# Transformer layer with cross-attention, gated causal attention and feed-forward part

A Trainium2 kernel in raw Bass, and a series of changes to it. Each change is traced through the code, then its result is given.

The kernel handles 128 batch items in 16 groups of 8, and every engine walks an (i, b) loop with its own share of the work. The per-item cross-attention runs in step n, while the projections, the gated attention and the feed-forward part of neighbouring groups fill the gaps, as the tables FILL1, FILL2, ENDING and BEGINNING list them. Those filler products go through four PSUM banks in rotation: `bank_table` gives each tile a bank and a use count, `bank_filled` tells the reader that the tile is complete, and `bank_drained` lets the Tensor engine use the bank again. Named semaphores such as `hat_ready`, `ob_ready` and `dec_ready` order the SBUF buffers between the engines. The residual sums live in two buffers, `x12[g % 2]`, and the final result goes through `ob` to the store.

## The inputs

The reference program's inputs, by name, type and shape:

~~~text
x: float32 [128, 32, 256]
ctx_768: float32 [128, 257, 192]
L0_xattn_Wq: float32 [256, 512]
L0_xattn_Wk: float32 [192, 512]
L0_xattn_Wv: float32 [192, 512]
L0_xattn_Wo: float32 [512, 256]
L0_xattn_bo: float32 [256]
L0_attn_ln_g: float32 [256]
L0_attn_ln_b: float32 [256]
L0_attn_Wx: float32 [256, 256]
L0_attn_Ww: float32 [256, 256]
L0_attn_bw: float32 [256]
L0_attn_Wk: float32 [256, 256]
L0_attn_Wv: float32 [256, 256]
L0_attn_Wr: float32 [256, 256]
L0_attn_Wo: float32 [256, 256]
L0_ffn_U1: float32 [256, 64]
L0_ffn_V1: float32 [64, 1024]
L0_ffn_b1: float32 [1024]
L0_ffn_U2: float32 [1024, 64]
L0_ffn_V2: float32 [64, 256]
L0_ffn_b2: float32 [256]
~~~

## The kernel

This version passes the check below. Parts that the changes do not touch are left out, as marked.

~~~python
from contextlib import ExitStack
import concourse.bass as bass
import concourse.mybir as mybir
import numpy as np
F32 = mybir.dt.float32
F32R = mybir.dt.float32r
U8 = mybir.dt.uint8
ACT = mybir.ActivationFunctionType
ALU = mybir.AluOpType
AX = mybir.AxisListType
B, S, D = 128, 32, 256
L, C = 257, 192
H, DH = 8, 64
INNER = H * DH
F, R = 1024, 64
G = 8
NG = B // G
T = G * S
P = 128
LP = L + 1
LT = 2
SCALE = DH ** -0.5
EPS = 1e-5
A_MIN = 2.0 ** -25
BLK = 8
NB = S // BLK
RING = 3
BANKS = 4
PREP, HERE, POST, FFN, END = 1, 0, -1, -2, -3
FILL1 = [["Sq", "Qf", "WV"], ["O2"], [], ["Qa0"], ["Qa1"], ["Qb"], [], ["Sp", "H0", "H2"]]
FILL2 = [[], ["Y3", "Y1", "XT"], ["Y2", "XT2", "q0", "q2"], ["z", "q1", "q3", "XT3"], ["k"], ["r"], ["Pf", "v"],
         ["TP"]]
NEXT, OLD, OLDER = NG - 1, NG - 2, NG - 3
ENDING = {(NG, 0): [("Sq", OLD), ("WV", NEXT), ("Qf", OLDER)], (NG, 1): [("O2", OLD), ("Y3", OLDER), ("Y1", NEXT)],
          (NG, 2): [("Y2", OLD), ("XT2", NEXT)], (NG, 3): [("z", NEXT)], (NG, 4): [("k", NEXT), ("XT3", OLD)],
          (NG, 5): [("r", NEXT), ("Pf", OLD)], (NG, 6): [("v", NEXT), ("H0", OLD)],
          (NG, 7): [("H2", OLD), ("Qf", OLD), ("Sp", NEXT)],
          (NG + 1, 0): [("Sq", NEXT), ("Y3", OLD), ("O2", NEXT)], (NG + 1, 2): [("Y2", NEXT)],
          (NG + 1, 3): [("XT3", NEXT)], (NG + 1, 4): [("Pf", NEXT)], (NG + 1, 5): [("H0", NEXT)],
          (NG + 1, 7): [("H2", NEXT), ("Qf", NEXT), ("Y3", NEXT)]}
BEGINNING = {1: ["XT"], 2: ["q0", "q2", "q1", "q3"], 3: ["Qa0"], 5: ["Qa1"], 6: ["Qb"]}
BUSY = {("Y2", OLD): 4, ("XT2", NEXT): 5, ("H2", OLD): 2, ("Y3", OLD): 1, ("O2", NEXT): 3, ("Y2", NEXT): 9,
        ("XT3", NEXT): 1, ("Pf", NEXT): 1, ("H2", NEXT): 3, ("Qf", NEXT): 1}
TILES = {"WV": ["WV0", "WV1"]}
for pair in ("H0 H1", "H2 H3"):
    TILES[pair.split()[0]] = pair.split()
TILES.update({n: [n + "e", n + "o"] for n in ("Qa0", "Qa1", "Qb")})
TILES.update({"Sp": ["S0", "S1"], "Sq": ["S2", "S3"]})
SHIFT = {"XT": PREP, "TP": HERE}
SHIFT.update({f"q{p}": PREP for p in range(4)})
SHIFT.update({n: PREP for n in ("Qa0", "Qa1", "Qb")})
SHIFT.update({n: POST for n in "WV Y1 XT2 z k r v Sp".split()})
SHIFT.update({n: FFN for n in "Sq O2 Y2 XT3 Pf H0 H2".split()})
SHIFT.update({n: END for n in ("Qf", "Y3")})
FIRST, LAST = -1, NG + 1
def fills(i, b):
    parts = []
    if i >= NG:
        return [ENDING.get((i, b), []), []]
    if i == FIRST:
        return [[(n, 0) for n in BEGINNING.get(b, [])], []]
    for table in (FILL1, FILL2):
        part = [(n, i + SHIFT[n]) for n in table[b] if 0 <= i + SHIFT[n] < NG]
        parts.append(part)
    if i == 0 and b == 2:
        parts[0].append(("VT", 0))
    if i == 0 and b == 4:
        parts[1].append(("WZ", 0))
    return parts
def bank_table():
    table = {}
    for i in range(FIRST, LAST + 1):
        for b in range(G):
            for part in fills(i, b):
                for name, g in part:
                    for n in TILES.get(name, [name]):
                        k = len(table)
                        table[n, g] = (k % BANKS, k // BANKS + 1)
    return table
BANK = bank_table()
HATS = 7
DECAYS = 5
class Chain:
    def __init__(self, engine, sem):
        self.engine, self.sem, self.k = engine, sem, 0
    def sign(self, instruction):
        instruction.then_inc(self.sem, 1)
        self.k += 1
        return self.k
    def need(self, k):
        self.engine.wait_ge(self.sem, k)
    def link(self, instruction):
        self.need(self.sign(instruction))
def build(nc, a, out):
    with ExitStack() as ctx:
        def sb(name, shape, dt=F32):
            return ctx.enter_context(nc.sbuf_tensor(name, shape, dt))
        def ps(name, shape):
            return ctx.enter_context(nc.psum_tensor(name, shape, F32))
        def sem(name):
            return ctx.enter_context(nc.semaphore(name))
# ... lines 102 to 174 left out
        scratch = nc.dram_tensor("tail_values", [B, INNER], F32, kind="Internal").ap()
        SMALL = [(mask_raw, a["mask"]), (bw_raw, a["bw"]), (head[:], a["head"]), (same[:], a["same"]),
                 (diag[:], a["diag"]), (vecs[:, 0:2], a["ln_g"]), (vecs[:, 2:4], a["ln_b"]),
                 (vecs[:, 6:14], a["b1"])]
        WEIGHTS = [(wv_w[:], a["wv"]), (tail_t, a["ctx_tail"]), (bo[:], a["bo"]), (wo_raw, a["wo"].rearrange("p c d -> p (c d)")),
# ... lines 180 to 182 left out
        W_S, W_B = 16 * len(SMALL), 16 * len(WEIGHTS)
        block = ctx.enter_context(nc.Block())
        @block.sync
        def _(sp):
            def load_t(n):
                if n >= RING:
                    sp.wait_ge(s["scores_ready"], 2 * (n - RING + 1))
                sp.dma_start(raw_t[n % RING][:], ctxt_v[n]).then_inc(ctxt_in[n % RING], 16)
            def load_n(n):
                if n >= RING:
                    sp.wait_ge(s["acc_ready"], 3 * (n - RING + 1))
                sp.dma_start(raw_n[n % RING][:], ctxn_v[n]).then_inc(ctxn_in[n % RING], 16)
            def load_x(g):
                if g > 0:
                    sp.wait_ge(s["xn0_ready"], g)
                sp.dma_start(xin[:], x_v[g]).then_inc(x_in, 16)
            def load_xb(g):
                if g > 0:
                    bank, k = BANK["Y1", g - 1]
                    sp.wait_ge(bank_drained[bank], k)
                sp.dma_start(xb[:], x_v[g]).then_inc(xb_in, 16)
# ... lines 204 to 215 left out
            def store(g):
                bank, k = BANK["Y3", g]
                sp.wait_ge(bank_drained[bank], k)
                sp.dma_start(out_v[g], ob[:]).then_inc(out_done, 16)
            load_x(0)
            sp.dma_start(ident[:], a["ident"]).then_inc(id_in, 16)
# ... lines 222 to 230 left out
            for i in range(0, LAST + 2):
                for b in range(G):
# ... lines 233 to 241 left out
                    if n + RING < B:
                        load_t(n + RING)
                        load_n(n + RING)
            sp.wait_ge(out_done, 16 * NG)
        @block.tensor
        def _(pe):
            mm = nc.tensor.matmul
            def tile(name, g):
                bank, k = BANK[name, g]
                if k > 1:
                    pe.wait_ge(bank_drained[bank], k - 1)
                return gb[bank]
            def done(name, g, last):
                last.then_inc(bank_filled[BANK[name, g][0]], 1)
            def drained(name, g):
                bank, k = BANK[name, g]
                pe.wait_ge(bank_drained[bank], k)
            def terms(out_, factors):
                products = [(w, x) for (w_h, w_l), (x_h, x_l) in factors
                            for w, x in ((w_h, x_h), (w_l, x_h), (w_h, x_l))]
                for k, (w, x) in enumerate(products):
                    last = mm(out_, w, x, start=k == 0, stop=k == len(products) - 1)
                return last
            def turn(name, g):
                x_, ready = {"XT": (xn0, "xn0_ready"), "XT2": (xn1, "xn1_ready"), "XT3": (xn2, "xn2_ready")}[name]
                out_ = tile(name, g)
                pe.wait_ge(s[ready], g + 1)
                for t in range(2):
                    for c in range(2):
                        last = nc.tensor.transpose(out_[:, c, t * P:(t + 1) * P], x_[:, t, c * P:(c + 1) * P],
                                                   ident[:])
                done(name, g, last)
            def q(p, g):
                out_ = tile(f"q{p}", g)
                drained("XT", g)
                if g == 0 and p == 0:
                    pe.wait_ge(s["wq_ready"], 1)
                p_ = slice(p * P, (p + 1) * P)
                last = terms(out_[:, 0], [((wq_h[:, c, p_], wq_l[:, c, p_]), (xt1_h[:, c], xt1_l[:, c]))
                                          for c in range(2)])
                done(f"q{p}", g, last)
# ... lines 283 to 294 left out
            def qk_rest(g):
                even, odd = tile("Qbe", g), tile("Qbo", g)
                for j in range(2):
                    for k in range(2):
                        p, half = j + 2 * k, slice(64 * k, 64 * k + 64)
                        last_even = mm(even[half, j], wk[0:64, p, P:C], qs[0:64, p], start=True, stop=True)
                        last_odd = mm(odd[half, j], wk[64:128, p, P:C], qs[64:128, p], start=True, stop=True)
                done("Qbe", g, last_even)
                done("Qbo", g, last_odd)
# ... lines 304 to 317 left out
            def turn_probs(n):
                pe.wait_ge(s["probs_ready"], n + 1)
                if n > 0:
                    pe.wait_ge(s["ptev_ready"], n)
                for r in range(2):
                    for t in range(LT):
                        last = nc.tensor.transpose(ptp[:, t, r * P:(r + 1) * P],
                                                   probs[n % 2][:, r, t * P:(t + 1) * P], ident[:])
                last.then_inc(s["pt_ready"], 1)
# ... lines 327 to 340 left out
            def tail_values():
                out_ = tile("VT", 0)
                pe.wait_ge(wb_in, W_B)
                flat = out_[:].rearrange("p c t -> p (c t)")
                mm(flat, tail_t[:, 0], wv_w[:, 0].rearrange("p h d -> p (h d)"), start=True, stop=False)
                last = mm(flat, tail_t[0:64, 1], wv_w[0:64, 1].rearrange("p h d -> p (h d)"), start=False, stop=True)
                done("VT", 0, last)
            def wz_product():
                out_ = tile("WZ", 0)
                pe.wait_ge(wb_in, W_B)
                for i in range(2):
                    for j in range(2):
                        last = mm(out_[:, i], wxt_raw[:, j, i * P:(i + 1) * P], ww_raw[:, j], start=j == 0,
                                  stop=j == 1)
                done("WZ", 0, last)
            def turn_tails(g):
                out_ = tile("TP", g)
                pe.wait_ge(s["ptm_ready"], (g + 1) * G)
                for r in range(2):
                    last = mm(out_[:, 0, 0:S], ptm[g % 2][:, r].rearrange("p a b h -> p (a b h)"), diag[:],
                              start=r == 0, stop=r == 1)
                done("TP", g, last)
# ... lines 363 to 365 left out
                def head(h, w, x_, start=False, stop=False):
                    return mm(out_[h // 4][64 * (h % 2):64 * (h % 2) + 64, h % 4 // 2], w, x_, start=start, stop=stop)
# ... lines 368 to 404 left out
            def v(g):
                out_ = tile("v", g)
                for t in range(2):
                    t_ = slice(t * P, (t + 1) * P)
                    last = terms(out_[:, t], [((xt2_h[:, c, t_], xt2_l[:, c, t_]), (w2_h[:, 1, c], w2_l[:, 1, c]))
                                              for c in range(2)])
                done("v", g, last)
            def s_tiles(c, g):
                even, odd = tile(f"S{2 * c}", g), tile(f"S{2 * c + 1}", g)
                pe.wait_ge(s["hat_ready"], HATS * (g + 1))
                pe.wait_ge(s["rhat_ready"], 2 * (g + 1))
                for t in range(2):
# ... lines 417 to 427 left out
            def o2_(g):
                out_ = tile("O2", g)
                drained("S3", g)
                drained("v", g)
                for j in range(8):
                    t, h = j // 4, j % 4
                    r0 = 64 * (h % 2)
                    last = mm(out_[r0:r0 + 64, h // 2, t * P:(t + 1) * P], vt[:, t, h * 64:(h + 1) * 64], s2[:, j],
                              start=True, stop=True)
                done("O2", g, last)
            def y2(g):
                out_ = tile("Y2", g)
                drained("O2", g)
                for t in range(2):
                    t_ = slice(t * P, (t + 1) * P)
                    last = terms(out_[:, t], [((o2_h[:, c, t_], o2_l[:, c, t_]), (wo2_h[:, c], wo2_l[:, c]))
                                              for c in range(2)])
                done("Y2", g, last)
            def pf_(g):
                out_ = tile("Pf", g)
                drained("XT3", g)
                for c in range(2):
                    last = mm(out_[:, 0], u1[:, c], xt3[:, c], start=c == 0, stop=c == 1)
                done("Pf", g, last)
            def hidden(i, g):
                even, odd = tile(f"H{i}", g), tile(f"H{i + 1}", g)
                drained("Pf", g)
                for c in range(2):
                    f = (2 * i + 2 * c) * P
                    last_even = mm(even[:, c], v1[0:64, f:f + P], pf[0:64], start=True, stop=True)
                    last_odd = mm(odd[:, c], v1[64:128, f + P:f + 2 * P], pf[64:128], start=True, stop=True)
                done(f"H{i}", g, last_even)
                done(f"H{i + 1}", g, last_odd)
            def qf_(g):
                out_ = tile("Qf", g)
                drained("H3", g)
                for c in range(8):
                    r0 = 64 * (c % 2)
                    last = mm(out_[r0:r0 + 64, 0], u2[:, c], hid[:, c], start=c < 2, stop=c > 5)
                done("Qf", g, last)
            def y3(g):
                out_ = tile("Y3", g)
                drained("Qf", g)
                for t in range(2):
                    last = mm(out_[:, t], qf[:, t * P:(t + 1) * P], v2[:], start=True, stop=True)
                done("Y3", g, last)
            steps = {"WV": wv, "Y1": y1, "v": v, "O2": o2_, "Y2": y2, "Pf": pf_, "Qf": qf_, "Y3": y3,
                     "TP": turn_tails, "VT": lambda g: tail_values(), "WZ": lambda g: wz_product()}
            for n in ("XT", "XT2", "XT3"):
                steps[n] = lambda g, n=n: turn(n, g)
            for n in "zkr":
                steps[n] = lambda g, n=n: project(n, g)
            for i in range(4):
                steps[f"q{i}"] = lambda g, i=i: q(i, g)
            steps["Sp"], steps["Sq"] = lambda g: s_tiles(0, g), lambda g: s_tiles(1, g)
            for j in range(2):
                steps[f"Qa{j}"] = lambda g, j=j: qk_wide(j, g)
            steps["Qb"] = qk_rest
            for i in (0, 2):
                steps[f"H{i}"] = lambda g, i=i: hidden(i, g)
            def stay_busy(count):
                pe.wait_ge(s["exp_ready"], 2 * B)
                for k in range(count):
                    mm(scores[:, 0, 0:256], ident[:], v1[:, 0:256], start=True, stop=True)
# ... lines 492 to 509 left out
        def _(act):
            go = nc.scalar.activation
            def wait_tile(name, g):
                bank, k = BANK[name, g]
                act.wait_ge(bank_filled[bank], k)
                return gb[bank]
            def drain(name, g, last):
                last.then_inc(bank_drained[BANK[name, g][0]], 1)
            def exps(n):
                act.wait_ge(s["nmax_ready"], n + 1)
                if n > 1:
                    act.wait_ge(s["ptm_ready"], n - 1)
                for r in range(2):
                    go(probs[n % 2][:, r, 0:L], scores[:, r, 0:L], ACT.Exp, bias=nmax[:, r:r + 1],
                       accum_out=rsum[:, r:r + 1]).then_inc(s["exp_ready"], 1)
            def pt_out(n):
                act.wait_ge(s["pt_ready"], n + 1)
                go(pt[:], ptp[:], ACT.Copy).then_inc(s["ptev_ready"], 1)
            def pc_out(n):
                act.wait_ge(s["acc_ready"], 3 * n + 3)
                b = n % G
                go(pc[:, :, b * S:(b + 1) * S],
                   acc[:].rearrange("p c (h s) -> p (c h) s", h=H)[:, 0:H + H // 2], ACT.Copy)\
                    .then_inc(s["pc_ready"], 1)
            def step(name, g):
                if name in ("Y1", "Y2", "Y3", "TP") or name[0] == "S":
                    return
                for n in TILES.get(name, [name]):
                    t = wait_tile(n, g)
                    if n == "XT":
                        go(xt1_h[:], t[:], ACT.Copy).then_inc(s["xt1_h_ready"], 1)
                    elif n == "XT2":
                        for c in range(2):
                            last = go(xt2[:, c], t[:, c], ACT.Identity, scale=vecs[:, c:c + 1],
                                      bias=vecs[:, 2 + c:3 + c])
                        drain(n, g, last)
                        bank, k = BANK["XT2", g]
                        act.wait_ge(bank_drained[bank], k)
                        go(xt2_h[:], xt2[:], ACT.Copy).then_inc(s["xt2_h_ready"], 1)
                    elif n == "XT3":
                        drain(n, g, go(xt3[:], t[:], ACT.Copy))
                    elif n[0] == "q":
                        drain(n, g, go(qs[:, int(n[1])], t[:, 0], ACT.Copy, scale=SCALE))
                    elif n[:2] in ("Qa", "Qb"):
                        of_batch = "p k (b s) -> p k b s"
                        if n[1] == "a":
                            h = 2 * int(n[2]) + (n[3] == "o")
                            to = qk[g % 2][:, :, 0:256].rearrange("p b (k h s) -> p k h b s", k=2, s=S)[:, :, h]
                        else:
                            to = qk[g % 2][:, :, 256:384].rearrange("p b (j o s) -> p o j b s", o=2, s=S)                                [:, int(n[2] == "o")]
                        drain(n, g, go(to, t[:].rearrange(of_batch, b=G), ACT.Copy))
                    elif n[:2] == "WV":
                        go(o_h[:, 2 * int(n[2]):2 * int(n[2]) + 2], t[:], ACT.Copy).then_inc(s["o_h_ready"], 1)
                    elif n == "VT":
                        drain(n, g, go(vt_all, t[:].rearrange("p c t -> p (c t)"), ACT.Copy))
                    elif n == "WZ":
                        go(wz_h[:], t[:], ACT.Copy).then_inc(s["wz_h_ready"], 1)
                    elif n == "z":
                        for c in range(2):
                            last = go(at[:, c], t[:, c], ACT.Tanh, scale=0.5, bias=vecs[:, 4 + c:5 + c])
                        last.then_inc(s["tanh_ready"], 1)
                        act.wait_ge(s["tanh_ready"], g + 1)
                        drain(n, g, go(at[:], at[:], ACT.Copy, scale=-0.5, bias=0.5))
                    elif n == "r":
                        drain(n, g, go(rt_[:], t[:], ACT.Tanh, scale=0.5))
                    elif n == "k":
                        drain(n, g, go(kt[:], t[:], ACT.Copy))
                    elif n == "v":
                        drain(n, g, go(vt[:], t[:], ACT.Copy))
                    elif n == "O2":
                        go(o2_h[:], t[:], ACT.Copy).then_inc(s["o2_h_ready"], 1)
                    elif n == "Pf":
                        drain(n, g, go(pf[:], t[:, 0], ACT.Copy))
                    elif n[0] == "H":
                        i = int(n[1])
                        for c in range(2):
                            f = 4 * (i // 2) + 2 * c + i % 2
                            last = go(hid[:, f], t[:, c], ACT.Gelu_apprx_tanh, bias=vecs[:, 6 + f:7 + f])
                        drain(n, g, last)
                    elif n == "Qf":
                        drain(n, g, go(qf[:], t[:, 0], ACT.Copy))
            act.dma_start(wq_raw, a["wq"].rearrange("p c d -> p (c d)")).then_inc(wq_in, 16)
            for dst, src in SMALL:
                act.dma_start(dst, src).then_inc(small_in, 16)
            act.wait_ge(s["half_ready"], 1)
            go(warm[:], half[:], ACT.Exp)
            act.wait_ge(s["xn0_ready"], 1)
            act.dma_start(xin[:], x_v[1]).then_inc(x_in, 16)
            for i in range(FIRST, LAST + 1):
                for b in range(G):
                    n = i * G + b
                    before, behind = fills(i, b)
                    if i == 1 and b == 0:
                        act.wait_ge(s["small_ready"], 1)
                    if i == 0 and b == 3:
                        act.wait_ge(s["weights_ready"], 1)
                    if 0 <= n < B:
                        pt_out(n)
                    if 0 <= n + 1 < B:
                        exps(n + 1)
                    for name, g in before:
                        step(name, g)
                    if i == 0 and b == 3:
                        bank, k = BANK["VT", 0]
                        act.wait_ge(bank_drained[bank], k)
                        act.dma_start(scratch, vt_all).then_inc(vt_out, 16)
                    if 0 <= n < B:
                        pc_out(n)
                    for name, g in behind:
                        step(name, g)
        @block.vector
        def _(dve):
            v_ = nc.vector
            chain = Chain(dve, s["dve_chain"])
            link, sign, need = chain.link, chain.sign, chain.need
            marks = {}
            def wait_tile(name, g):
                bank, k = BANK[name, g]
                dve.wait_ge(bank_filled[bank], k)
                return gb[bank]
            def drain(name, g, last):
                last.then_inc(bank_drained[BANK[name, g][0]], 1)
            def drained(name, g):
                bank, k = BANK[name, g]
                dve.wait_ge(bank_drained[bank], k)
            def norm_stats(x, ln):
                for t in range(2):
                    last = v_.bn_stats(stats[:, ln, t], x[:, t])
                link(last)
                for t in range(2):
                    last = v_.bn_aggr(mv[:, ln, t], stats[:, ln, t])
                link(last)
                v_.tensor_scalar(ve[:, ln], mv[:, ln, :, 1], EPS * EPS / (1.0 + EPS) if ln == 1 else EPS, None,
                                 ALU.add).then_inc(s[f"var{ln}_ready"], 1)
            def norm_apply(x, ln, g, xn_):
                dve.wait_ge(s[f"rstd{ln}_ready"], g + 1)
                for t in range(2):
                    last = v_.tensor_scalar(xn_[:, t], x[:, t], mv[:, ln, t, 0:1], rstd[:, ln, t:t + 1],
                                            ALU.subtract, ALU.mult)
                last.then_inc(s[f"xn{ln}_ready"], 1)
            def nmaxs(n):
                dve.wait_ge(s["scores_ready"], 2 * n + 2)
                v_.tensor_reduce(nmax[:], scores[:, :, 0:L], AX.X, ALU.max, negate=True)\
                    .then_inc(s["nmax_ready"], 1)
            def norm_probs(n):
                dve.wait_ge(s["exp_ready"], 2 * n + 2)
                link(v_.reciprocal(rinv[:], rsum[:]))
                p_ = probs[n % 2]
                v_.tensor_tensor(p_[:, :, 0:L], p_[:, :, 0:L],
                                 rinv[:].rearrange("p (r o) -> p r o", o=1).to_broadcast([P, 2, L]),
                                 ALU.mult).then_inc(s["probs_ready"], 1)
            a4, su4, inv4 = (x.rearrange("p (n j) -> p n j", j=4)
                             for x in (at[:].rearrange("p c t -> p (c t)"), su[:], inv[:]))
# ... lines 663 to 665 left out
            def decay(g, k, instruction):
                instruction.then_inc(s["dec_ready"], 1)
            def decayed(g, k):
                dve.wait_ge(s["dec_ready"], DECAYS * g + k)
            by_half = "p (m h j) -> p m h j"
            def step(n, g):
                if n == "ln0":
                    dve.wait_ge(x_in, 16 * (g + 1))
                    norm_stats(xin, 0)
                elif n == "xn0":
                    if g > 0:
                        bank, k = BANK["XT", g - 1]
                        dve.wait_ge(bank_filled[bank], k)
                    norm_apply(xin, 0, g, xn0)
                elif n == "xn1":
                    norm_apply(x12[g % 2], 1, g, xn1)
                elif n == "xn2":
                    norm_apply(x12[g % 2], 2, g, xn2)
                elif n == "XT":
                    t = wait_tile(n, g)
                    dve.wait_ge(s["xt1_h_ready"], g + 1)
                    drain(n, g, v_.tensor_tensor(xt1_l[:], t[:], xt1_h[:].bitcast(F32), ALU.subtract))
                elif n == "XT2":
                    dve.wait_ge(s["xt2_h_ready"], g + 1)
                    v_.tensor_tensor(xt2_l[:], xt2[:], xt2_h[:].bitcast(F32), ALU.subtract)\
                        .then_inc(s["xt2_l_ready"], 1)
                elif n[:2] == "WV":
                    j = int(n[2])
                    t = wait_tile(n, g)
                    dve.wait_ge(s["o_h_ready"], 2 * g + j + 1)
                    j_ = slice(2 * j, 2 * j + 2)
                    drain(n, g, v_.tensor_tensor(o_l[:, j_], t[:], o_h[:, j_].bitcast(F32), ALU.subtract))
                elif n == "O2":
                    t = wait_tile(n, g)
                    dve.wait_ge(s["o2_h_ready"], g + 1)
                    drain(n, g, v_.tensor_tensor(o2_l[:], t[:], o2_h[:].bitcast(F32), ALU.subtract))
                elif n == "WZ":
                    t = wait_tile(n, g)
                    dve.wait_ge(s["wz_h_ready"], 1)
                    drain(n, g, v_.tensor_tensor(wz_l[:], t[:], wz_h[:].bitcast(F32), ALU.subtract))
                elif n == "psp":
                    t = wait_tile("TP", g)
                    drain("TP", g, v_.tensor_tensor(
                        psp[:], t[:, 0:1, 0:S].to_broadcast([P, G, S]),
                        same[:].rearrange("p (b o) -> p b o", o=1).to_broadcast([P, G, S]), ALU.mult))
                elif n == "Y1":
                    dve.wait_ge(s["xb_ready"], g + 1)
                    t = wait_tile(n, g)
                    drain(n, g, v_.tensor_tensor(x12[g % 2][:], t[:], xb[:], ALU.add))
                    drained("Y1", g)
                    norm_stats(x12[g % 2], 1)
                elif n == "Y2":
                    t = wait_tile(n, g)
                    drain(n, g, v_.tensor_tensor(x12[g % 2][:], t[:], x12[g % 2][:], ALU.add))
                    drained("Y2", g)
                    norm_stats(x12[g % 2], 2)
                elif n == "Y3":
                    dve.wait_ge(s["ob_ready"], g + 1)
                    t = wait_tile(n, g)
                    drain(n, g, v_.tensor_tensor(ob[:], t[:], ob[:], ALU.add))
                elif n[0] == "S":
                    t = wait_tile(n, g)
                    c, e = int(n[1]) // 2, int(n[1]) % 2
                    drain(n, g, v_.copy_predicated(s2[:, 2 * c + e:2 * c + e + 5:4],
                                                   mask[:].rearrange("p (o q) -> p o q", o=1).to_broadcast([P, 2, P]),
                                                   t[:, 0].rearrange("p (t q) -> p t q", t=2)))
                elif n == "su":
                    drained("z", g)
                    link(v_.tensor_scalar(su4[:, :, 2:3], a4[:, :, 3:4], A_MIN, None, ALU.max))
                    link(v_.scalar_tensor_tensor(su4[:, :, 1:2], a4[:, :, 2:3], A_MIN, su4[:, :, 2:3], ALU.max,
                                                 ALU.mult))
                    decay(g, 1, v_.scalar_tensor_tensor(su4[:, :, 0:1], a4[:, :, 1:2], A_MIN, su4[:, :, 1:2],
                                                        ALU.max, ALU.mult))
                    decayed(g, 1)
                    decay(g, 2, v_.scalar_tensor_tensor(tot1, a4[:, :, 0:1], A_MIN, su4[:, :, 0:1], ALU.max,
                                                        ALU.mult))
                elif n[0] == "i":
                    j = int(n[1])
                    marks[n] = sign(v_.reciprocal(inv4[:, :, j:j + 1], su4[:, :, j:j + 1]))
                elif n == "ti":
                    decayed(g, 2)
                    decay(g, 3, v_.reciprocal(itot[:].rearrange("p (m o) -> p m o", o=1), halves[:, :, 1:2]))
                elif n == "pr":
                    need(marks["i2"])
                    decay(g, 5, v_.tensor_tensor(pr[:], inv[:].rearrange("p (m h j) -> p m h j", h=2, j=4)[:, :, 1],
                                                 halves[:, :, 1:2].to_broadcast([P, T // 4, 4]), ALU.mult))
                elif n == "rh":
                    drained("r", g)
                    decayed(g, 5)
                    for h, factor in enumerate((inv[:].rearrange(by_half, h=2, j=4)[:, :, 0], pr[:])):
                        v_.scalar_tensor_tensor(rhat[:].rearrange(by_half, h=2, j=4)[:, :, h],
                                                rt_[:].rearrange("p c t -> p (c t)").rearrange(by_half, h=2, j=4)
                                                [:, :, h], 1.0, factor, ALU.add, ALU.mult)\
                            .then_inc(s["rhat_ready"], 1)
                elif n == "cf":
                    v_.tensor_copy(cf[:, :, 0:9:4], firsts[:, :, 1:NB])
                    link(v_.tensor_tensor(wb[:].rearrange("p n (q o) -> p (n q) o", o=1), halves[:, :, 0:1],
                                          halves[:, :, 1:2], ALU.mult))
                    link(v_.tensor_tensor(cf[:, :, 3:8:4], wb[:, :, 1:3], firsts[:, :, 2:4], ALU.mult))
                    decay(g, 4, v_.tensor_tensor(cf[:, :, 6:7], wb[:, :, 1:2], cf[:, :, 7:8], ALU.mult))
            GAPS = [[["psp-1"], [], ["S2-2", "S3-2", "WV0-1", "WV1-1"]],
                    [[], [], ["O2-2", "Y3-3", "Y1-1"]],
                    [["XT+1", "xn1-1"], [], []],
                    [["Y2-2"], ["XT2-1", "xn2-2"], []],
                    [[], ["su-1"], ["ti-1", "i0-1"]],
                    [[], ["cf-1"], ["i1-1"]],
                    [["i2-1", "pr-1"], [], ["rh-1", "ln0+2"]],
                    [[], ["S0-1", "S1-1"], ["xn0+2"]]]
            def gap(i, b, k):
                for item in GAPS[b][k]:
                    n, g = item[:-2], i + int(item[-2:])
                    if 0 <= g < NG:
                        step(n, g)
            v_.memset(half[:], -0.5).then_inc(s["half_ready"], 1)
            step("ln0", 0)
            step("xn0", 0)
            def split(raw, hi, lo, then=None):
                link(v_.tensor_copy(hi, raw))
                last = v_.tensor_tensor(lo, raw, hi.bitcast(F32), ALU.subtract)
                if then is not None:
                    last.then_inc(then, 1)
            def constants():
                dve.wait_ge(s["wq_ready"], 1)
                v_.memset(vsp[:], 0.0).then_inc(s["zeros_ready"], 1)
                v_.memset(s2[:], 0.0)
                v_.memset(su[:], 1.0)
                v_.memset(inv[:], 1.0)
                v_.memset(khat[:], 0.0)
                dve.wait_ge(small_in, W_S)
                v_.tensor_copy(mask[:], mask_raw)
                v_.tensor_scalar(vecs[:, 4:6], bw_raw, 0.5, None, ALU.mult)
                v_.tensor_scalar(vecs[:, 0:2], vecs[:, 0:2], (1.0 + EPS) ** -0.5, None, ALU.mult)\
                    .then_inc(s["small_ready"], 1)
                dve.wait_ge(s["small_ready"], 1)
            whole, of_three = "p c d -> p (c d)", "p w c d -> p (w c d)"
            w2_parts = [x[:].rearrange(of_three) for x in (w2_h, w2_l)]
            dve.wait_ge(wq_in, 16)
            split(wq_raw, wq_h[:].rearrange(whole), wq_l[:].rearrange(whole), s["wq_ready"])
            for i in range(FIRST, LAST + 2):
                for b in range(G):
# ... lines 806 to 815 left out
                    if (i, b) == (0, 0):
                        dve.wait_ge(wb_in, W_B)
                        split(w2_raw[:, 0:1024], *(x[:, 0:1024] for x in w2_parts))
                    if (i, b) == (0, 1):
# ... lines 820 to 827 left out
        def _(pool):
            p_ = nc.gpsimd
            def drained(name, g):
                bank, k = BANK[name, g]
                pool.wait_ge(bank_drained[bank], k)
            def tail_column(n):
                g, b = n // G, n % G
                pool.wait_ge(s["probs_ready"], n + 1)
                if b == 0 and g > 1:
                    bank, k = BANK["TP", g - 2]
                    pool.wait_ge(bank_filled[bank], k)
                p_.tensor_tensor(ptm[g % 2][:, :, :, b],
                                 probs[n % 2][:, :, L - 1:L].rearrange("p r (o u) -> p r o u", o=1)
                                 .to_broadcast([P, 2, 2, H]), head[:], ALU.mult).then_inc(s["ptm_ready"], 1)
            def hat(n, g):
                done, decays = HATS * g, DECAYS * g
                own = khat[:].rearrange("p (q s) -> p q s", q=NB)[:, :, 0:2 * T]\
                    .rearrange("p q (n i) -> p q n i", i=S)
                of_block = "p (n q h j) -> p q n h j"
                k_, su_ = (x.rearrange(of_block, q=NB, h=2, j=4)
                           for x in (kt[:].rearrange("p c t -> p (c t)"), su[:]))
                by_half = "p (m h j) -> p m h j"
                if n == "k0":
                    drained("k", g)
                    pool.wait_ge(s["dec_ready"], decays + 1)
                    i = p_.tensor_tensor(own[:, :, :, 0:4], k_[:, :, :, 0], su_[:, :, :, 0], ALU.mult)
                elif n == "k1":
                    i = p_.tensor_tensor(ke[:].rearrange(by_half, h=2, j=4)[:, :, 1],
                                         kt[:].rearrange("p c t -> p (c t)").rearrange(by_half, h=2, j=4)[:, :, 1],
                                         su[:].rearrange(by_half, h=2, j=4)[:, :, 1], ALU.mult)
                elif n == "k2":
                    pool.wait_ge(s["dec_ready"], decays + 3)
                    pool.wait_ge(s["hat_ready"], done + 2)
                    i = p_.tensor_tensor(own[:, :, :, 4:8], ke[:].rearrange(of_block, q=NB, h=2, j=4)[:, :, :, 1],
                                         itot[:].rearrange("p (n q o) -> p q n o", q=NB, o=1)
                                         .to_broadcast([P, NB, T // 16, 4]), ALU.mult)
                elif n == "k3":
                    pool.wait_ge(s["hat_ready"], done + 1)
                    i = p_.tensor_tensor(ke[:].rearrange(of_block, q=NB, h=2, j=4)[:, :, :, 0], own[:, :, :, 0:4],
                                         tot[:].rearrange("p (n q h) -> p q n h", q=NB, h=2)[:, :, :, 1:2]
                                         .to_broadcast([P, NB, T // 16, 4]), ALU.mult)
                elif n[0] == "x":
                    q = int(n[1])
                    pool.wait_ge(s["dec_ready"], decays + 4)
                    pool.wait_ge(s["hat_ready"], done + 4)
                    n_blocks = "p (n i) -> p n i"
                    i = p_.tensor_tensor(
                        khat[:, q * 2 * T:(q + 1) * 2 * T].rearrange(n_blocks, i=S)[:, :, 0:q * BLK]
                        .rearrange("p n (b e) -> p n b e", e=BLK),
                        ke[:].rearrange(n_blocks, i=S)[:, :, 0:q * BLK].rearrange("p n (b e) -> p n b e", e=BLK),
                        cf[:, :, 3 * q - 3:4 * q - 3].rearrange("p n (b o) -> p n b o", o=1)
                        .to_broadcast([P, T // 16, q, BLK]), ALU.mult)
                i.then_inc(s["hat_ready"], 1)
            def rows(x):
                return x[:].rearrange("p (o d) -> p o d", o=1).to_broadcast([P, 2, D])
            def residual(g):
                if g == 0:
                    pool.wait_ge(wb_in, W_B)
                pool.wait_ge(xb_in, 16 * (g + 1))
                p_.tensor_tensor(xb[:], xb[:], rows(bo), ALU.add).then_inc(s["xb_ready"], 1)
            def residual2(g):
                drained("Y2", g)
                if g > 0:
                    pool.wait_ge(out_done, 16 * g)
                p_.tensor_tensor(ob[:], x12[g % 2][:], rows(b2), ALU.add).then_inc(s["ob_ready"], 1)
            def rstds(ln, g):
                pool.wait_ge(s[f"var{ln}_ready"], g + 1)
                p_.tensor_tensor(rstd[:, ln], ve[:, ln], half[:], ALU.pow).then_inc(s[f"rstd{ln}_ready"], 1)
            STEPS = [[[], []], [[], ["ln1-1"]], [[], []], [["ln2-2"], []], [[], ["xb+0"]],
                     [["k0-1", "k1-1"], ["k2-1", "k3-1", "x1-1", "x2-1", "x3-1"]], [[], []],
                     [["ln0+2"], ["ob-2"]]]
            def part(i, b, k):
                for item in STEPS[b][k]:
                    name, g = item[:-2], i + int(item[-2:])
                    if 0 <= g < NG:
                        if name[:2] == "ln":
                            rstds(int(name[2]), g)
                        elif name == "xb":
                            residual(g)
                        elif name == "ob":
                            residual2(g)
                        else:
                            hat(name, g)
            pool.wait_ge(s["half_ready"], 1)
            rstds(0, 0)
            pool.wait_ge(small_in, W_S)
            for i in range(FIRST, LAST + 1):
                for b in range(G):
                    n = i * G + b
                    part(i, b, 0)
                    if 0 <= n + 1 < B:
                        tail_column(n + 1)
                    part(i, b, 1)
def causal_mask():
    t = np.arange(P)
    key, query = t[:, None], t[None, :]
    return ((key // S == query // S) & (key <= query)).astype(np.float32)
def chunks(w, p=P):
    return np.ascontiguousarray(w.reshape(-1, p, w.shape[-1]).transpose(1, 0, 2))
def kernel(x, ctx_768, L0_xattn_Wq, L0_xattn_Wk, L0_xattn_Wv, L0_xattn_Wo, L0_xattn_bo, L0_attn_ln_g,
# ... lines 928 to 951 left out
    def column(v):
        return np.ascontiguousarray(np.asarray(v).reshape(-1, P).T)
    def rows(v):
        return np.ascontiguousarray(np.broadcast_to(np.asarray(v), (P, D)))
# ... lines 956 to 969 left out
    a = {n: nc.dram_tensor(f"in_{n}", v.shape, mybir.dt.from_np(v.dtype), kind="ExternalInput").ap()
         for n, v in arrays.items()}
    out = nc.dram_tensor("out", (B * S, D), F32, kind="ExternalOutput").ap()
# ... lines 973 to 976 left out
~~~

## The check

Each version is built for the chip and then run in the instruction-level simulator with its race detector on. The run must end, and the outputs must be finite and agree with the reference within bounds. A version can fail by a data race (a PSUM bank conflict among them), a semaphore race, a deadlock, NaN or inf, wrong values, a read of memory that it has not written, or a refusal by the build. The simulator fills memory that was never written with NaN and refuses most reads of bytes that still belong to an earlier tile.

## Change 1, to the kernel above

~~~diff
--- before.py
+++ after.py
@@ -710,6 +710,8 @@
                         same[:].rearrange("p (b o) -> p b o", o=1).to_broadcast([P, G, S]), ALU.mult))
                 elif n == "Y1":
                     dve.wait_ge(s["xb_ready"], g + 1)
+                    if g > 1:
+                        dve.wait_ge(s["ob_ready"], g - 1)
                     t = wait_tile(n, g)
                     drain(n, g, v_.tensor_tensor(x12[g % 2][:], t[:], xb[:], ALU.add))
                     drained("Y1", g)
@@ -771,8 +773,11 @@
                     [[], ["cf-1"], ["i1-1"]],
                     [["i2-1", "pr-1"], [], ["rh-1", "ln0+2"]],
                     [[], ["S0-1", "S1-1"], ["xn0+2"]]]
+            AT_END = [list(x) for x in GAPS]
+            AT_END[1] = [[], [], ["O2-2", "Y1-1"]]
+            AT_END[3] = GAPS[3][:2] + [["Y3-3"]]
             def gap(i, b, k):
-                for item in GAPS[b][k]:
+                for item in (AT_END if i >= NG else GAPS)[b][k]:
                     n, g = item[:-2], i + int(item[-2:])
                     if 0 <= g < NG:
                         step(n, g)
~~~

The change makes Y1 wait on ob_ready for group g - 2 and, through AT_END, moves the Vector engine's Y3 behind Y1 and Y2 in the last iterations. Two things are to be checked: whether residual2 can raise ob_ready to g - 1 without needing that same Y1, and whether Y3's later drain still lets the Tensor engine, with ENDING unchanged, reuse its bank without a cyclic wait.

`residual2(g - 2)` reads `x12[g % 2]` and raises `ob_ready` to g - 1, so Y1's write follows that read. It asks for `drained("Y2", g - 2)` and for `out_done` of `16 * (g - 2)`, whose last store follows Y3 of group g - 3. The Vector engine takes that Y3 at i = g, b = 1 and that Y2 at i = g, b = 3; for g = 15 this is i = 15, where `GAPS` still rules. Y1 of group g comes at i = g + 1, after both, so its new wait asks for nothing that Y1 itself produces.

At i = 16 `ENDING` lists O2 of 14, Y3 of 13, Y1 of 15, Y2 of 14, XT2 of 15, z of 15. With four banks, z waits for the drain of Y3. Before Y3 the Vector engine takes O2, Y1, xn1, Y2, XT2 and xn2, and every tile these need is filled before z.

At i = 17 the list is, after Sq of 15, Y3 of 14, then O2, Y2, XT3 and Pf of 15. Pf waits for Y3, and the steps ahead of Y3 need tiles only up to Y2. No wait points forward, and Y3 of 13, 14 and 15 is each taken once.

Verdict: it passes the check.

Result: the version passed the check.

## Change 2, to the kernel above

~~~diff
--- before.py
+++ after.py
@@ -31,16 +31,16 @@
 FILL2 = [[], ["Y3", "Y1", "XT"], ["Y2", "XT2", "q0", "q2"], ["z", "q1", "q3", "XT3"], ["k"], ["r"], ["Pf", "v"],
          ["TP"]]
 NEXT, OLD, OLDER = NG - 1, NG - 2, NG - 3
-ENDING = {(NG, 0): [("Sq", OLD), ("WV", NEXT), ("Qf", OLDER)], (NG, 1): [("O2", OLD), ("Y3", OLDER), ("Y1", NEXT)],
-          (NG, 2): [("Y2", OLD), ("XT2", NEXT)], (NG, 3): [("z", NEXT)], (NG, 4): [("k", NEXT), ("XT3", OLD)],
-          (NG, 5): [("r", NEXT), ("Pf", OLD)], (NG, 6): [("v", NEXT), ("H0", OLD)],
-          (NG, 7): [("H2", OLD), ("Qf", OLD), ("Sp", NEXT)],
-          (NG + 1, 0): [("Sq", NEXT), ("Y3", OLD), ("O2", NEXT)], (NG + 1, 2): [("Y2", NEXT)],
-          (NG + 1, 3): [("XT3", NEXT)], (NG + 1, 4): [("Pf", NEXT)], (NG + 1, 5): [("H0", NEXT)],
-          (NG + 1, 7): [("H2", NEXT), ("Qf", NEXT), ("Y3", NEXT)]}
+ENDING = {(NG, 0): [("Sq", OLD), ("WV", NEXT)], (NG, 1): [("O2", OLD), ("Y1", NEXT)],
+          (NG, 2): [("Y2", OLD), ("Qf", OLDER), ("XT2", NEXT)], (NG, 3): [("Y3", OLDER), ("z", NEXT)],
+          (NG, 4): [("k", NEXT), ("XT3", OLD)], (NG, 5): [("r", NEXT), ("Pf", OLD)],
+          (NG, 6): [("v", NEXT), ("H0", OLD)], (NG, 7): [("H2", OLD), ("Sp", NEXT)],
+          (NG + 1, 0): [("Sq", NEXT), ("O2", NEXT)], (NG + 1, 1): [("Qf", OLD), ("Y2", NEXT)],
+          (NG + 1, 2): [("Y3", OLD)], (NG + 1, 3): [("XT3", NEXT)], (NG + 1, 4): [("Pf", NEXT)],
+          (NG + 1, 5): [("H0", NEXT)], (NG + 1, 7): [("H2", NEXT), ("Qf", NEXT), ("Y3", NEXT)]}
 BEGINNING = {1: ["XT"], 2: ["q0", "q2", "q1", "q3"], 3: ["Qa0"], 5: ["Qa1"], 6: ["Qb"]}
-BUSY = {("Y2", OLD): 4, ("XT2", NEXT): 5, ("H2", OLD): 2, ("Y3", OLD): 1, ("O2", NEXT): 3, ("Y2", NEXT): 9,
-        ("XT3", NEXT): 1, ("Pf", NEXT): 1, ("H2", NEXT): 3, ("Qf", NEXT): 1}
+BUSY = {("Qf", OLDER): 5, ("Y3", OLDER): 8, ("H2", OLD): 2, ("O2", NEXT): 1, ("Y3", OLD): 15,
+        ("XT3", NEXT): 4, ("Pf", NEXT): 2, ("H2", NEXT): 9, ("Qf", NEXT): 2}
 TILES = {"WV": ["WV0", "WV1"]}
 for pair in ("H0 H1", "H2 H3"):
     TILES[pair.split()[0]] = pair.split()
@@ -710,6 +710,8 @@
                         same[:].rearrange("p (b o) -> p b o", o=1).to_broadcast([P, G, S]), ALU.mult))
                 elif n == "Y1":
                     dve.wait_ge(s["xb_ready"], g + 1)
+                    if g > 1:
+                        dve.wait_ge(s["ob_ready"], g - 1)
                     t = wait_tile(n, g)
                     drain(n, g, v_.tensor_tensor(x12[g % 2][:], t[:], xb[:], ALU.add))
                     drained("Y1", g)
~~~

The change moves Qf and Y3 of the last groups later in ENDING, retunes BUSY, and makes Y1 wait on ob_ready; GAPS is unchanged. Two things are to be checked: whether Y1's wait on ob_ready orders its write of x12[g % 2] after residual2's read, and whether the Vector engine's order of Y3 and Y1 in GAPS can be served by the Tensor engine's order in ENDING.

`residual2(13)` reads `x12[1]`, and that same instruction raises `ob_ready` to 14. Y1 of group 15 writes `x12[15 % 2]` and now waits for `g - 1`, which is 14. The write comes after the read, so the first place holds.

At i = 16, b = 1 the Vector engine follows `"O2-2", "Y3-3", "Y1-1"`: O2 of 14, Y3 of 13, Y1 of 15. The new `ENDING` fills O2 of 14 and Y1 of 15 at b = 1, Y2 of 14, Qf of 13 and XT2 of 15 at b = 2, and Y3 of 13 only at b = 3. Having drained O2, the Vector engine stops in `wait_tile` for Y3.

The Tensor engine fills Y1, Y2 and Qf and comes to XT2, where `turn` waits for `xn1_ready` of 16. That count comes from xn1 of group 15, which the Vector engine takes after Y1, behind the Y3 it is stuck on. Y3 is also four tiles after Y1 and so needs Y1's bank, still undrained. The Vector engine waits for Y3, Y3 stands behind XT2, and XT2 waits for the Vector engine: a deadlock.

Verdict: it deadlocks.

Result: the version deadlocked.

~~~text
DeadlockException: Deadlock detected!
simulate(): machine quiescent with 28 timeline(s) still parked — deadlock:
  core 0 I-10256: parked on SemWait { wait: SyncWait { sync_type: semaphore, id: 118, ant_name: Some("bank_filled2"), wait_mode: sem_ge_imm, wait_value: Some(130), wait_reg: None }, receive_overhead_ns: 8 }
  core 0 I-10257: parked on DeviceAcquire { device: Engine { engine: Activation, component: WAIT_STAGE }, role: OTHER, parts: DeviceParts { mask: 65535, mode: 0 } }
  core 0 I-10259: parked on DeviceAcquire { device: Engine { engine: Activation, component: WAIT_STAGE }, role: OTHER, parts: DeviceParts { mask: 65535, mode: 0 } }
  core 0 I-10261: parked on DeviceAcquire { device: Engine { engine: Activation, component: WAIT_STAGE }, role: OTHER, parts: DeviceParts { mask: 65535, mode: 0 } }
[cut]
~~~

## Change 3, to the kernel above

~~~diff
--- before.py
+++ after.py
@@ -868,7 +868,7 @@
                                          .to_broadcast([P, NB, T // 16, 4]), ALU.mult)
                 elif n[0] == "x":
                     q = int(n[1])
-                    pool.wait_ge(s["dec_ready"], decays + 4)
+                    pool.wait_ge(s["dec_ready"], decays + 5)
                     pool.wait_ge(s["hat_ready"], done + 4)
                     n_blocks = "p (n i) -> p n i"
                     i = p_.tensor_tensor(
@@ -877,6 +877,14 @@
                         ke[:].rearrange(n_blocks, i=S)[:, :, 0:q * BLK].rearrange("p n (b e) -> p n b e", e=BLK),
                         cf[:, :, 3 * q - 3:4 * q - 3].rearrange("p n (b o) -> p n b o", o=1)
                         .to_broadcast([P, T // 16, q, BLK]), ALU.mult)
+                else:
+                    h = int(n[1])
+                    drained("r", g)
+                    pool.wait_ge(s["dec_ready"], decays + 4)
+                    factor = pr[:] if h else inv[:].rearrange(by_half, h=2, j=4)[:, :, 0]
+                    i = p_.tensor_tensor(rhat[:].rearrange(by_half, h=2, j=4)[:, :, h],
+                                         rt_[:].rearrange("p c t -> p (c t)").rearrange(by_half, h=2, j=4)[:, :, h],
+                                         factor, ALU.mult)
                 i.then_inc(s["hat_ready"], 1)
             def rows(x):
                 return x[:].rearrange("p (o d) -> p o d", o=1).to_broadcast([P, 2, D])
@@ -894,10 +902,12 @@
                 pool.wait_ge(s[f"var{ln}_ready"], g + 1)
                 p_.tensor_tensor(rstd[:, ln], ve[:, ln], half[:], ALU.pow).then_inc(s[f"rstd{ln}_ready"], 1)
             STEPS = [[[], []], [[], ["ln1-1"]], [[], []], [["ln2-2"], []], [[], ["xb+0"]],
-                     [["k0-1", "k1-1"], ["k2-1", "k3-1", "x1-1", "x2-1", "x3-1"]], [[], []],
-                     [["ln0+2"], ["ob-2"]]]
+                     [["ln0+2"], ["r0-1", "r1-1"]],
+                     [["k0-1", "k1-1", "k2-1", "k3-1", "x1-1", "x2-1", "x3-1"], []], [[], ["ob-2"]]]
+            AT_END = {(5, 0): ["k0-1", "k1-1"], (5, 1): ["k2-1", "k3-1", "x1-1", "x2-1", "x3-1"], (6, 0): [],
+                      (6, 1): ["r0-1", "r1-1"]}
             def part(i, b, k):
-                for item in STEPS[b][k]:
+                for item in AT_END[b, k] if i >= NG and (b, k) in AT_END else STEPS[b][k]:
                     name, g = item[:-2], i + int(item[-2:])
                     if 0 <= g < NG:
                         if name[:2] == "ln":
~~~

The change adds r0 and r1 to Pool's hat, writing rhat, moves the k and x steps to b = 6 with an AT_END exception, and raises the x steps' dec_ready wait. Two things are to be checked: whether hat_ready counts, with r0 and r1 included, match HATS and the waits in hat and s_tiles, and whether r0 and r1 are ordered with the Vector engine's accesses to rhat, inv and pr.

`HATS` stays 7, yet `hat` now has nine items per group, each ending in `i.then_inc(s["hat_ready"], 1)`. For group 0, r0 and r1 run at (1, 5) and raise `hat_ready` to 2; k0, k1 and k2 follow at (1, 6). k2 reads the half of `ke` that k1 writes, and its guard is `pool.wait_ge(s["hat_ready"], done + 2)` with done = 0. The two counts once meant k0 and k1; r0 and r1 now supply them. k2 passes with k1 unconfirmed, and its read of `ke` races with k1's write. The GPSIMD page of the Trainium skill warns of stale reads across cores only, and k1 and k2 use the same partitions, so this pair breaks the detector's rule.

Further faults stand on a chip too. rh still writes `rhat`, and r0 and r1 overwrite it without rh's added 1.0: `"ln0+2"` at (1, 5) waits for a `var0_ready` count that the Vector engine raises at (1, 6), behind `"rh-1"`. At i = 14 and 15, with no `"ln0+2"` left, r1 reads `pr` after the fourth `dec_ready` count of its group, while `pr` signals the fifth. `s_tiles` passes at seven counts, before x2 and x3. The first is an ordered overwrite, the second comes later and the third needs k2 first; the `ke` pair conflicts within the Pool's own queue.

Verdict: it fails with a data race.

Result: the version failed with a data race.

~~~text
RaceCondition: Single-core race (core 0)
READ(ke) without proper synchronization with prior op WRITE(ke) which is Pool instruction #31, but this READ is only synchronized with Pool instructions through #29.
Prior Instruction I-12609 :  PL TensorTensor out=[dt.float32@ke_set+4:[[512, 128], [8, 64], [1, 4]]] in=[dt.float32@kt_set+4:[[512, 128], [8, 64], [1, 4]], dt.float32@su_set+4:[[512, 128], [8, 64], [1, 4]]] op=AluOpType.mult  update:S[hat_ready]++1
Current Instruction I-12612 :  PL TensorTensor wait:S[hat_ready]>=2 out=[dt.float32@khat_set+4:[[2080, 128], [520, 4], [32, 16], [1, 4]]] in=[dt.float32@ke_set+4:[[512, 128], [8, 4], [32, 16], [1, 4]], dt.float32@itot_set:[[64, 128], [1, 4], [4, 16], [0, 4]]] op=AluOpType.mult  update:S[hat_ready]++1
~~~

## Change 4, to the kernel above

~~~diff
--- before.py
+++ after.py
@@ -868,7 +868,7 @@
                                          .to_broadcast([P, NB, T // 16, 4]), ALU.mult)
                 elif n[0] == "x":
                     q = int(n[1])
-                    pool.wait_ge(s["dec_ready"], decays + 4)
+                    pool.wait_ge(s["dec_ready"], decays + 5)
                     pool.wait_ge(s["hat_ready"], done + 4)
                     n_blocks = "p (n i) -> p n i"
                     i = p_.tensor_tensor(
@@ -877,6 +877,14 @@
                         ke[:].rearrange(n_blocks, i=S)[:, :, 0:q * BLK].rearrange("p n (b e) -> p n b e", e=BLK),
                         cf[:, :, 3 * q - 3:4 * q - 3].rearrange("p n (b o) -> p n b o", o=1)
                         .to_broadcast([P, T // 16, q, BLK]), ALU.mult)
+                else:
+                    h = int(n[1])
+                    drained("r", g)
+                    pool.wait_ge(s["dec_ready"], decays + 4)
+                    factor = pr[:] if h else inv[:].rearrange(by_half, h=2, j=4)[:, :, 0]
+                    i = p_.tensor_tensor(rhat[:].rearrange(by_half, h=2, j=4)[:, :, h],
+                                         rt_[:].rearrange("p c t -> p (c t)").rearrange(by_half, h=2, j=4)[:, :, h],
+                                         factor, ALU.mult)
                 i.then_inc(s["hat_ready"], 1)
             def rows(x):
                 return x[:].rearrange("p (o d) -> p o d", o=1).to_broadcast([P, 2, D])
@@ -894,8 +902,8 @@
                 pool.wait_ge(s[f"var{ln}_ready"], g + 1)
                 p_.tensor_tensor(rstd[:, ln], ve[:, ln], half[:], ALU.pow).then_inc(s[f"rstd{ln}_ready"], 1)
             STEPS = [[[], []], [[], ["ln1-1"]], [[], []], [["ln2-2"], []], [[], ["xb+0"]],
-                     [["k0-1", "k1-1"], ["k2-1", "k3-1", "x1-1", "x2-1", "x3-1"]], [[], []],
-                     [["ln0+2"], ["ob-2"]]]
+                     [["ln0+2", "k0-1", "k1-1"], ["k2-1", "k3-1", "x1-1", "x2-1", "x3-1"]], [[], ["r0-1", "r1-1"]],
+                     [[], ["ob-2"]]]
             def part(i, b, k):
                 for item in STEPS[b][k]:
                     name, g = item[:-2], i + int(item[-2:])
~~~

The change adds r0 and r1 to Pool's hat at b = 6, writing rhat, moves ln0 to b = 5, and raises the x steps' dec_ready wait. Two things are to be checked: whether rhat gets its intended values with r0, r1 and the Vector engine's rh step ordered, and whether hat_ready, raised by all Pool steps, matches HATS in hat and s_tiles.

The Vector engine's rh step still writes `rhat` as `(rt_ + 1.0) * factor` and raises `rhat_ready` twice. r0 and r1 write the same two halves of `rhat` as `rt_` times the factor, without the added 1. The Pool never asks for `rhat_ready` there, but its `"ln0+2"` at (1, 5) waits for a `var0_ready` count that the Vector engine raises at (1, 6), behind `"rh-1"`. For group 0, r0 and r1 therefore come after rh and overwrite the intended value.

`HATS` is still 7. For group 0 the Pool runs k0 to k3 and x1 to x3 at (1, 5), which makes seven increments, then `tail_column(15)`, then r0 and r1 at (1, 6) as the eighth and ninth. `s_tiles` for group 0 waits for `hat_ready` of 7 and `rhat_ready` of 2. The first is met by x3 and the second by rh, so its matmuls read `rhat` without waiting for r0's write: a race.

From group 1 on, the counts are also shifted. k2 waits for `done + 2` = 9, which group 0 alone has reached, so k1's write of `ke` is uncovered. That lies at (2, 5), after the Sp of group 0 at (1, 7), so `rhat` is met first.

Verdict: it fails with a data race.

Result: the version failed with a data race.

~~~text
RaceCondition: Single-core race (core 0)
READ(rhat) without proper synchronization with prior op WRITE(rhat) which is Pool instruction #36, but this READ is only synchronized with Pool instructions through #34.
Prior Instruction I-12622 :  PL TensorTensor wait:S[dec_ready]>=4 out=[dt.float32@rhat_set:[[512, 128], [8, 64], [1, 4]]] in=[dt.float32@rt_set:[[512, 128], [8, 64], [1, 4]], dt.float32@inv_set:[[512, 128], [8, 64], [1, 4]]] op=AluOpType.mult  update:S[hat_ready]++1
Current Instruction I-1601 :  PE Matmult wait:S[rhat_ready]>=2 out=[dt.float32@gb0_set:[[512, 128], [32, 4], [1, 8]]] in=[dt.float32@rhat_set:[[512, 64], [32, 4], [1, 8]], dt.float32@khat_set:[[2080, 64], [1, 128]]] start_tensor_calc=True stop_tensor_calc=True tile_size=(64, 128) tile_position=(0, 0) 
~~~

## Change 5, on top of change 1

~~~diff
--- before.py
+++ after.py
@@ -31,16 +31,16 @@
 FILL2 = [[], ["Y3", "Y1", "XT"], ["Y2", "XT2", "q0", "q2"], ["z", "q1", "q3", "XT3"], ["k"], ["r"], ["Pf", "v"],
          ["TP"]]
 NEXT, OLD, OLDER = NG - 1, NG - 2, NG - 3
-ENDING = {(NG, 0): [("Sq", OLD), ("WV", NEXT), ("Qf", OLDER)], (NG, 1): [("O2", OLD), ("Y3", OLDER), ("Y1", NEXT)],
-          (NG, 2): [("Y2", OLD), ("XT2", NEXT)], (NG, 3): [("z", NEXT)], (NG, 4): [("k", NEXT), ("XT3", OLD)],
-          (NG, 5): [("r", NEXT), ("Pf", OLD)], (NG, 6): [("v", NEXT), ("H0", OLD)],
-          (NG, 7): [("H2", OLD), ("Qf", OLD), ("Sp", NEXT)],
-          (NG + 1, 0): [("Sq", NEXT), ("Y3", OLD), ("O2", NEXT)], (NG + 1, 2): [("Y2", NEXT)],
-          (NG + 1, 3): [("XT3", NEXT)], (NG + 1, 4): [("Pf", NEXT)], (NG + 1, 5): [("H0", NEXT)],
-          (NG + 1, 7): [("H2", NEXT), ("Qf", NEXT), ("Y3", NEXT)]}
+ENDING = {(NG, 0): [("Sq", OLD), ("WV", NEXT)], (NG, 1): [("O2", OLD), ("Y1", NEXT)],
+          (NG, 2): [("Y2", OLD), ("Qf", OLDER), ("XT2", NEXT)], (NG, 3): [("Y3", OLDER), ("z", NEXT)],
+          (NG, 4): [("k", NEXT), ("XT3", OLD)], (NG, 5): [("r", NEXT), ("Pf", OLD)],
+          (NG, 6): [("v", NEXT), ("H0", OLD)], (NG, 7): [("H2", OLD), ("Sp", NEXT)],
+          (NG + 1, 0): [("Sq", NEXT), ("O2", NEXT)], (NG + 1, 1): [("Qf", OLD), ("Y2", NEXT)],
+          (NG + 1, 2): [("Y3", OLD)], (NG + 1, 3): [("XT3", NEXT)], (NG + 1, 4): [("Pf", NEXT)],
+          (NG + 1, 5): [("H0", NEXT)], (NG + 1, 7): [("H2", NEXT), ("Qf", NEXT), ("Y3", NEXT)]}
 BEGINNING = {1: ["XT"], 2: ["q0", "q2", "q1", "q3"], 3: ["Qa0"], 5: ["Qa1"], 6: ["Qb"]}
-BUSY = {("Y2", OLD): 4, ("XT2", NEXT): 5, ("H2", OLD): 2, ("Y3", OLD): 1, ("O2", NEXT): 3, ("Y2", NEXT): 9,
-        ("XT3", NEXT): 1, ("Pf", NEXT): 1, ("H2", NEXT): 3, ("Qf", NEXT): 1}
+BUSY = {("Qf", OLDER): 5, ("Y3", OLDER): 8, ("H2", OLD): 2, ("O2", NEXT): 1, ("Y3", OLD): 15,
+        ("XT3", NEXT): 4, ("Pf", NEXT): 2, ("H2", NEXT): 9, ("Qf", NEXT): 2}
 TILES = {"WV": ["WV0", "WV1"]}
 for pair in ("H0 H1", "H2 H3"):
     TILES[pair.split()[0]] = pair.split()
~~~

The change moves Qf and Y3 of the last groups later in ENDING and sets new BUSY counts, leaving every engine's step code as it was. Two things are to be checked: whether the Vector engine's AT_END order takes the tiles so that each bank_filled and bank_drained wait can be met, and whether Y1's write of x12[g % 2] stays behind residual2's read for group g - 2.

At i = 16 `ENDING` lists O2 of 14, Y1 of 15, Y2 of 14, Qf of 13, XT2 of 15, Y3 of 13, z of 15. Through `AT_END` the Vector engine takes O2, Y1, Y2 and Y3 of the same groups. At i = 17 the list begins with Sq and O2 of 15, Qf of 14, Y2 of 15, Y3 of 14, and the Vector engine takes S2, S3, O2, Y2, Y3; Y3 of 15 is last on both sides. The Scalar engine walks `fills` itself. With four banks a tile waits for the drain four places back, and both drainers work in list order, so no drain stands behind the tile that needs it. Data waits point back too: XT2 needs xn1 after Y1, and Y3 needs `drained("Qf", g)`.

`residual2(13)` reads `x12[1]` and raises `ob_ready` to 14. Y1 of 15 waits for `g - 1` = 14 before it writes `x12[1]`, without leaning on Y3. That count is reachable: `residual2(13)` needs Y2 of 13, drained at (15, 3), and the store of group 12, whose Y3 was at (15, 1). Both precede Y1 on the Vector engine.

Verdict: it passes the check.

Result: the version passed the check.

## Change 6, on top of change 5

~~~diff
--- before.py
+++ after.py
@@ -40,7 +40,7 @@
           (NG + 1, 5): [("H0", NEXT)], (NG + 1, 7): [("H2", NEXT), ("Qf", NEXT), ("Y3", NEXT)]}
 BEGINNING = {1: ["XT"], 2: ["q0", "q2", "q1", "q3"], 3: ["Qa0"], 5: ["Qa1"], 6: ["Qb"]}
 BUSY = {("Qf", OLDER): 5, ("Y3", OLDER): 8, ("H2", OLD): 2, ("O2", NEXT): 1, ("Y3", OLD): 15,
-        ("XT3", NEXT): 4, ("Pf", NEXT): 2, ("H2", NEXT): 9, ("Qf", NEXT): 2}
+        ("XT3", NEXT): 3, ("Pf", NEXT): 2, ("H2", NEXT): 1, ("Qf", NEXT): 2}
 TILES = {"WV": ["WV0", "WV1"]}
 for pair in ("H0 H1", "H2 H3"):
     TILES[pair.split()[0]] = pair.split()
@@ -460,8 +460,9 @@
                 done(f"H{i + 1}", g, last_odd)
             def qf_(g):
                 out_ = tile("Qf", g)
-                drained("H3", g)
                 for c in range(8):
+                    if c % 4 == 0:
+                        drained(f"H{c // 2 + 1}", g)
                     r0 = 64 * (c % 2)
                     last = mm(out_[r0:r0 + 64, 0], u2[:, c], hid[:, c], start=c < 2, stop=c > 5)
                 done("Qf", g, last)
@@ -603,6 +604,8 @@
                         act.wait_ge(s["small_ready"], 1)
                     if i == 0 and b == 3:
                         act.wait_ge(s["weights_ready"], 1)
+                    if (i, b) == (NG + 1, 2):
+                        go(warm[:], half[:], ACT.Gelu_apprx_tanh)
                     if 0 <= n < B:
                         pt_out(n)
                     if 0 <= n + 1 < B:
~~~

The change lowers two BUSY counts, splits qf_'s wait into drained("H1") and drained("H3"), and adds a Gelu_apprx_tanh activation on warm near the end. Two things are to be checked: whether the drains of H1 and H3 cover every chunk of hid that the matmuls after each wait read, and whether the added activation's accesses to warm and half are ordered with the others.

The Scalar engine writes `hid[:, f]` with `f = 4 * (i // 2) + 2 * c + i % 2`: H0 gives chunks 0 and 2, H1 gives 1 and 3, H2 gives 4 and 6, H3 gives 5 and 7. In `qf_` the test `c % 4 == 0` holds at c = 0 and c = 4, where `c // 2 + 1` is 1 and 3. So `drained("H1", g)` stands before the matmuls on chunks 0 to 3, and `drained("H3", g)` before those on 4 to 7. `TILES` puts H0 before H1 and H2 before H3, and the Trainium skill's PSUM page calls the Scalar engine's queue strict FIFO, so the later tile's drain covers its partner. Both halves of `hid` are covered, and the `start` and `stop` flags are unchanged.

The added activation at (17, 2) writes `warm` and reads `half`. The earlier write of `warm`, the `ACT.Exp` one, is covered by the Scalar engine's own waits for `tanh_ready`, which its later Tanh activations on z raise. `half` is set by one `memset` that raises `half_ready`, and the Scalar engine waits for that count before its main loop; `rstds` on the Pool only reads `half`. The lower `BUSY` counts shorten `stay_busy`, whose matmuls raise no semaphore.

Verdict: it passes the check.

Result: the version passed the check.
